# A change to a kernel

A Trainium2 kernel in raw Bass for eight cores. Each change is traced through the code before it is run; then its result is given, and at the end why.

## The inputs

From the reference program:

~~~python
kernel_name = 'mk_dlrm_tower_d1_rec_r8_34e5f5'
~~~

The reference program's inputs, by name, type and shape, before any split over the cores:

~~~text
dense_ctx: float32 [1024, 16]
ids: int32 [1024, 39]
tbl_0: float32 [12500, 16]
tbl_1: float32 [125000, 16]
tbl_2: float32 [1250, 16]
tbl_3: float32 [125000, 16]
tbl_4: float32 [12500, 16]
tbl_5: float32 [125000, 16]
tbl_6: float32 [125000, 16]
tbl_7: float32 [1000, 16]
tbl_8: float32 [1250, 16]
tbl_9: float32 [12500, 16]
tbl_10: float32 [12500, 16]
tbl_11: float32 [1000, 16]
tbl_12: float32 [1000, 16]
tbl_13: float32 [125000, 16]
tbl_14: float32 [125000, 16]
tbl_15: float32 [125000, 16]
tbl_16: float32 [1000, 16]
tbl_17: float32 [125000, 16]
tbl_18: float32 [1250, 16]
tbl_19: float32 [1000, 16]
tbl_20: float32 [125000, 16]
tbl_21: float32 [1000, 16]
tbl_22: float32 [1250, 16]
tbl_23: float32 [12500, 16]
tbl_24: float32 [125000, 16]
tbl_25: float32 [125000, 16]
tbl_26: float32 [1250, 16]
tbl_27: float32 [1000, 16]
tbl_28: float32 [1250, 16]
tbl_29: float32 [12500, 16]
tbl_30: float32 [125000, 16]
tbl_31: float32 [1250, 16]
tbl_32: float32 [125000, 16]
tbl_33: float32 [1000, 16]
tbl_34: float32 [125000, 16]
tbl_35: float32 [1000, 16]
tbl_36: float32 [1000, 16]
tbl_37: float32 [12500, 16]
tbl_38: float32 [12500, 16]
W_top1: float32 [272, 512]
b_top1: float32 [512]
W_top2: float32 [512, 256]
b_top2: float32 [256]
W_top3: float32 [256, 1]
L0_rec_W1: float32 [128, 39, 39]
L0_rec_b1: float32 [128]
L0_rec_W2: float32 [128, 128, 39]
L0_rec_b2: float32 [128]
~~~

## The kernel

This version passes the check below.

~~~python
from contextlib import ExitStack
import numpy as np
import concourse.bass as bass
from concourse import mybir
F32 = mybir.dt.float32
F32R = mybir.dt.float32r
I32 = mybir.dt.int32
U32 = mybir.dt.uint32
U8 = mybir.dt.uint8
ALU = mybir.AluOpType
ACT = mybir.ActivationFunctionType
AX_X = mybir.AxisListType.X
CORES = 8
P = 128
BANK = 512
J = 3
FIRST_TILES = (1, 1, 2)
RING = 5
DVE_BANKS = (2, 5, 8)
def shapes(rows, M, D):
    per_tile = P // D
    tiles = list(FIRST_TILES)
    tiles += [J] * ((rows // per_tile - sum(tiles)) // J)
    gathers = [(n * per_tile + J - 1) // J for n in tiles]
    assert sum(tiles) * per_tile == rows and tiles[-1] == J
    return gathers, tiles
def build(nc, a, y_out_dram):
    M, D, S = a["M"], a["D"], a["S"]
    H1, H2 = a["W_top1"].shape[1], a["W_top2"].shape[1]
    DC = a["dense"].shape[0]
    ROWS = a["dense"].shape[1]
    gathers, tiles = shapes(ROWS, M, D)
    NGR, NT = len(gathers), sum(tiles)
    JM = J * M
    SHIFTS = (M + 1) // 2
    CH = (SHIFTS + J - 1) // J
    LAST_ROWS = (SHIFTS - J * (CH - 1)) * M
    PIECES = [(0, CH // 2), (CH // 2, CH - 1), (CH - 1, CH)]
    NP = len(PIECES)
    MB = BANK // S
    NQ = (M + MB - 1) // MB
    per_tile = P // D
    dve_banks = list(DVE_BANKS)
    act_banks = [q for q in range(NQ) if q not in dve_banks]
    NA, NV = len(act_banks), len(dve_banks)
    gather0 = [sum(gathers[:g]) for g in range(NGR)]
    tile0 = [sum(tiles[:g]) for g in range(NGR)]
    group_of = [g for g in range(NGR) for _ in range(tiles[g])]
    width = [J * n * D for n in gathers]
    used = [n * P for n in tiles]
    WIDE = max(used)
    AB = MB * NA - (MB * NQ - M)
    BLOCKS = AB + 1
    assert act_banks[-1] == NQ - 1 and (NA, NV, AB) == (7, 3, 27)
    assert NQ == 2 * RING and S == P and BANK % used[0] == 0
    FIRST_GATHERS = 12
    GATHERS = {(t, v): 2 if t < 4 and v < 2 else 1 for t in range(8) for v in range(3)}
    def pool_adds(t):
        return 1 if t < 4 else 3
    def pool_steps(t):
        return sum(pool_adds(n) for n in range(t))
    def fold_adds(t):
        return 7 if pool_adds(t) == 1 else 6
    def fold_steps(t):
        return sum(fold_adds(n) for n in range(t))
    def fields(q):
        return range(MB * q, min(MB * q + MB, M))
    def piece_rows(n):
        return JM if n < NP - 1 else LAST_ROWS
    with ExitStack() as ctx:
        def sb(name, shape, dt=F32):
            return ctx.enter_context(nc.sbuf_tensor(name, shape, dt))
        def sem(name):
            return ctx.enter_context(nc.semaphore(name))
        y_bank = ctx.enter_context(nc.psum_tensor("y_bank", [P, RING, BANK], F32))
        x1_bank = ctx.enter_context(nc.psum_tensor("x1_bank", [P, BANK], F32))
        x0_bank = ctx.enter_context(nc.psum_tensor("x0_bank", [P, BANK], F32))
        p2_bank = ctx.enter_context(nc.psum_tensor("p2_bank", [P, BANK], F32))
        circle = [nc.dram_tensor(f"circle{g}", [2 * M, width[g]], F32, kind="Internal").ap() for g in range(NGR)]
        idx_parts = sb("idx_parts", [JM, 2, sum(gathers)], I32)
        sel_raw = sb("sel_raw", [JM, CH + 1, JM], U8)
        sel = sb("sel", [JM, CH + 1, JM], F32R)
        row_mask = sb("row_mask", [JM, J])
        apart = sb("apart", [JM, J, gathers[0] * D])
        apart_high = sb("apart_high", [JM, J, gathers[0] * D], F32R)
        apart_low = sb("apart_low", [JM, J, gathers[0] * D], F32R)
        idx = sb("idx", [JM, sum(gathers)], I32)
        emb = sb("emb", [JM, sum(gathers) * D])
        near = sb("near", [JM, 2, WIDE])
        pairs = sb("pairs", [JM, 2, CH, WIDE])
        w1_parts = sb("w1_parts", [JM, 2, CH, S])
        w1_sum, w1_other = w1_parts[:, 0], w1_parts[:, 1]
        w2_high = sb("w2_high", [P, M * S], F32R)
        w2_low = sb("w2_low", [P, M * S], F32R)
        ident = sb("ident", [M, M])
        row_sum = sb("row_sum", [P, per_tile])
        b1_col = sb("b1_col", [P, 1])
        x0 = sb("x0", [P, 2, J * M])
        x1_full = sb("x1_full", [P, 2, WIDE])
        x1_high = sb("x1_high", [P, 2, WIDE], F32R)
        x1_low = sb("x1_low", [P, 2, WIDE], F32R)
        scaled = sb("scaled", [P, 2, BLOCKS, S])
        w2_raw = sb("w2_raw", [P, M * S])
        x2 = sb("x2", [P, 2, S])
        p1 = sb("p1", [P, ROWS])
        p2 = sb("p2", [P, ROWS])
        dense = sb("dense", [DC, ROWS])
        wt1 = sb("wt1", [P, 2, H1])
        wt1_dense = sb("wt1_dense", [DC, H1])
        wt2 = sb("wt2", [P, H1 // P, H2])
        wt3 = sb("wt3", [P, H2 // P])
        bt1 = sb("bt1", [P, H1 // P])
        bt2 = sb("bt2", [P, H2 // P])
        h1 = sb("h1", [P, H1 // P, ROWS])
        h2 = sb("h2", [P, H2 // P, ROWS])
        y_row = sb("y_row", [1, ROWS])
        idx_in = sem("idx_in")
        idx_ready = sem("idx_ready")
        gathered = [sem(f"gathered{g}") for g in range(NGR)]
        circle_out = [sem(f"circle_out{g}") for g in range(NGR)]
        pairs_in = [sem(f"pairs_in{g}") for g in range(NGR)]
        small_in = sem("small_in")
        w1_in = sem("w1_in")
        sel_in = sem("sel_in")
        sel_rounded = sem("sel_rounded")
        apart_step = sem("apart_step")
        apart_split = sem("apart_split")
        spread = sem("spread")
        near_copied = sem("near_copied")
        w2_in = [sem(f"w2_in{n}") for n in range(NQ // 2)]
        mask_in = sem("mask_in")
        top_in = sem("top_in")
        w1_step = sem("w1_step")
        w2_rounded = sem("w2_rounded")
        w2_split = sem("w2_split")
        paired = sem("paired")
        x0_turned = sem("x0_turned")
        x0_copied = sem("x0_copied")
        l1_done = sem("l1_done")
        x1_rounded = sem("x1_rounded")
        x1_split = sem("x1_split")
        p1_reduced = sem("p1_reduced")
        y_for_act = sem("y_for_act")
        y_for_dve = sem("y_for_dve")
        act_scaled = sem("act_scaled")
        dve_read = sem("dve_read")
        fold_step = sem("fold_step")
        pool_added = sem("pool_added")
        folded = sem("folded")
        p2_summed = sem("p2_summed")
        p2_copied = sem("p2_copied")
        top_sum = sem("top_sum")
        h1_by_act = sem("h1_by_act")
        h1_by_dve = sem("h1_by_dve")
        h2_by_act = sem("h2_by_act")
        h2_by_dve = sem("h2_by_dve")
        y_copied = sem("y_copied")
        y_out = sem("y_out")
        block = ctx.enter_context(nc.Block())
        SMALL = 16 * 5
        TOP = 16 * 7
        CHUNK_BANKS = (CH + 1) * used[0] // BANK
        SUM_AFTER = 1
        h1_banks = [x1_bank[:, 0:ROWS], x0_bank[:, 0:ROWS], y_bank[:, 1, 0:ROWS], y_bank[:, 2, 0:ROWS]]
        h2_banks = [y_bank[:, 0, 0:ROWS], y_bank[:, 3, 0:ROWS]]
        out_bank = y_bank[0:1, RING - 1, 0:ROWS]
        def w2_cols(q):
            return slice(q * BANK, q * BANK + S * len(fields(q)))
        def w2_to_low(engine, q):
            cols = w2_cols(q)
            engine.wait_ge(w2_rounded, q + 1)
            return engine.tensor_tensor(w2_low[:, cols], w2_raw[:, cols], w2_high[:, cols].bitcast(F32), ALU.subtract)
        def bank_blocks(n):
            return slice(MB * n, MB * n + len(fields(act_banks[n])))
        def form_pairs(engine, g, n):
            c0, c1 = PIECES[n]
            rows = piece_rows(n)
            out = pairs[0:rows, g % 2, c0:c1, 0:used[g]]
            if g == 0:
                engine.wait_ge(near_copied, 1)
                engine.wait_ge(spread, CHUNK_BANKS)
                far = y_bank[0:rows, 0:CHUNK_BANKS, :].rearrange("p b n -> p (b n)")
                far = far.rearrange("p (c n) -> p c n", n=used[0])[:, 1 + c0:1 + c1, :]
            else:
                engine.wait_ge(pairs_in[g], 16 * 2 * J)
                far = out
            base = near[0:rows, g % 2, 0:used[g]].unsqueeze(1).to_broadcast([rows, c1 - c0, used[g]])
            return engine.tensor_tensor(out, far, base, ALU.mult)
        IN_FIRST = {"pe": {-1: {5: [0, 1], 6: [2, 3], 7: [4, 5], 8: ["x0", 6]}},
                    "act": {-1: {5: ["maps"]}},
                    "dve": {-1: {1: [0, 1, 2], 2: ["x0", "maps"]}}}
        IN_ONE = {"pe": {-1: {3: [0], 4: [1], 5: [2], 6: [3], 7: [4, 5], 8: ["x0", 6]}},
                  "act": {-1: {5: ["maps"]}},
                  "dve": {-1: {0: [0], 1: [1, 2], 2: ["x0", "maps"]}}}
        IN_TWO = {"pe": {-2: {4: [0], 6: [1], 8: [2], 9: [3]}, -1: {0: ["x0"], 1: [4], 2: [5], 3: [6]}},
                  "act": {-1: {3: ["maps"]}},
                  "dve": {-2: {0: [0], 1: [1], 2: [2]}, -1: {1: ["x0", "maps"]}}}
        IN_THREE = {"pe": {-3: {2: [0], 4: [1], 7: [2]}, -2: {2: [3], 4: [4], 7: [5]}, -1: {0: ["x0"], 2: [6]}},
                    "act": {-1: {3: ["maps"]}},
                    "dve": {-4: {2: [0]}, -3: {2: [1]}, -2: {2: [2]}, -1: {1: ["x0", "maps"]}}}
        PLANS = {1: IN_FIRST, 2: IN_ONE, 3: IN_TWO}
        def planned(engine, t, place):
            found = []
            for g in range(1, NGR):
                plan = PLANS.get(g, IN_THREE)[engine]
                found += [(g, task) for task in plan.get(t - tile0[g], {}).get(place, [])]
            return found
        @block.sync
        def _(sp):
            sp.dma_start(idx_parts[:, :, :], a["idx"]).then_inc(idx_in, 16)
            sp.dma_start(sel_raw[:, :, :], a["sel"]).then_inc(sel_in, 16)
            sp.dma_start(row_mask[:, :], a["row_mask"]).then_inc(mask_in, 16)
            sp.dma_start(ident[:, :], a["ident"]).then_inc(small_in, 16)
            sp.dma_start(b1_col[:, :], a["b1"]).then_inc(small_in, 16)
            sp.dma_start(row_sum[:, :], a["row_sum"]).then_inc(small_in, 16)
            for n in range(2):
                sp.dma_start(scaled[:, n, AB, :], a["b2"].to_broadcast([P, S])).then_inc(small_in, 16)
            for g in range(1, NGR):
                n = gathers[g] * D
                sp.wait_ge(gathered[g], 16 * gathers[g])
                for j in range(J):
                    src = emb[j * M:(j + 1) * M, gather0[g] * D:gather0[g] * D + n]
                    dst = circle[g][:, j * n:(j + 1) * n].rearrange("(r f) c -> f r c", f=M)
                    sp.dma_start(dst, src.unsqueeze(1).to_broadcast([M, 2, n])).then_inc(circle_out[g], 16)
                sp.wait_ge(circle_out[g], 16 * J)
                if g >= 2:
                    sp.wait_ge(l1_done, g - 1)
                    sp.wait_ge(x0_turned, g - 1)
                for j in range(J):
                    chunks = CH if (CH - 1) * J + j < SHIFTS else CH - 1
                    rows = circle[g][j:j + M, 0:used[g]]
                    shifted = bass.AP(rows.tensor, rows.offset,
                                      [[width[g], M], [J * width[g], chunks], [1, used[g]]])
                    sp.dma_start(pairs[j * M:(j + 1) * M, g % 2, 0:chunks, 0:used[g]], shifted).then_inc(pairs_in[g], 16)
                    sp.dma_start(near[j * M:(j + 1) * M, g % 2, 0:used[g]],
                                 circle[g][0:M, 0:used[g]]).then_inc(pairs_in[g], 16)
                if g == 3:
                    sp.dma_start(dense[:, :], a["dense"]).then_inc(top_in, 16)
                    sp.dma_start(wt1_dense[:, :], a["W_top1"][2 * P:2 * P + DC, :]).then_inc(top_in, 16)
                    sp.dma_start(wt1[:, :, :], a["W_top1"][0:2 * P, :].rearrange("(c p) n -> p c n", p=P)).then_inc(top_in, 16)
                    sp.dma_start(wt2[:, :, :], a["W_top2"].rearrange("(c p) n -> p c n", p=P)).then_inc(top_in, 16)
                    sp.dma_start(wt3[:, :], a["W_top3"]).then_inc(top_in, 16)
                    sp.dma_start(bt1[:, :], a["b_top1"]).then_inc(top_in, 16)
                    sp.dma_start(bt2[:, :], a["b_top2"]).then_inc(top_in, 16)
            sp.wait_ge(y_copied, 1)
            sp.dma_start(y_out_dram, y_row[:, :]).then_inc(y_out, 16)
            sp.wait_ge(y_out, 16)
        @block.gpsimd
        def _(pool):
            def gather(begin, end):
                for n in range(begin, end):
                    g = [g for g in range(NGR) if n >= gather0[g]][-1]
                    pool.indirect_dma_start(emb[:, n * D:(n + 1) * D], None, a["table"],
                                            bass.IndirectOffsetOnAxis(ap=idx[:, n:n + 1].bitcast(U32), axis=0)
                                            ).then_inc(gathered[g], 16)
            pool.wait_ge(idx_in, 16)
            pool.tensor_tensor(idx[:, :], idx_parts[:, 0, :], idx_parts[:, 1, :], ALU.add).then_inc(idx_ready, 1)
            pool.wait_ge(idx_ready, 1)
            def add_bank(t, n):
                pool.wait_ge(act_scaled, NA * t + 5 + n)
                if n:
                    pool.wait_ge(pool_added, pool_steps(t) + n)
                pool.tensor_tensor(scaled[:, t % 2, 12:16, :], scaled[:, t % 2, 12:16, :],
                                   scaled[:, t % 2, 16 + 4 * n:20 + 4 * n, :], ALU.add).then_inc(pool_added, 1)
            def add_last(t, n):
                pool.wait_ge(act_scaled, NA * t + 3 + n)
                if n:
                    pool.wait_ge(pool_added, pool_steps(t) + n)
                pool.tensor_tensor(scaled[:, t % 2, 4:8, :], scaled[:, t % 2, 4:8, :],
                                   scaled[:, t % 2, 8 + 4 * n:12 + 4 * n, :], ALU.add).then_inc(pool_added, 1)
            done = FIRST_GATHERS
            gather(0, done)
            for t in range(NT):
                for v in range(NV):
                    pool.wait_ge(y_for_dve, NV * t + v + 1)
                    if v < 2 and t and pool_adds(t - 1) == 3:
                        pool.wait_ge(fold_step, fold_steps(t - 1) + 1 + v)
                        add_bank(t - 1, v + 1)
                    elif v == 2 and t < NT - 1:
                        if t:
                            pool.wait_ge(folded, t)
                        add_bank(t, 0)
                    gather(done, done + GATHERS.get((t, v), 0))
                    done += GATHERS.get((t, v), 0)
            for n in range(3):
                add_last(NT - 1, n)
            assert done == sum(gathers)
        @block.tensor
        def _(pe):
            def turn_x0(g):
                if g == 0:
                    pe.wait_ge(small_in, SMALL)
                    pe.wait_ge(near_copied, 1)
                else:
                    pe.wait_ge(pairs_in[g], 16 * 2 * J)
                    pe.wait_ge(x0_copied, g)
                for u in range(tiles[g]):
                    mm = pe.transpose(x0_bank[:, u * M:(u + 1) * M], near[0:M, g % 2, u * P:(u + 1) * P], ident[:, :])
                mm.then_inc(x0_turned, 1)
            def spread_x0():
                pe.wait_ge(sel_rounded, 1)
                pe.wait_ge(apart_split, 1)
                for c in range(CH + 1):
                    begin = c * used[0] % BANK
                    dst = y_bank[0:JM, c * used[0] // BANK, begin:begin + used[0]]
                    for part, last in (apart_low, False), (apart_high, True):
                        mm = pe.matmul(dst, sel[:, c, :], part[:, :, :].rearrange("p j n -> p (j n)")[:, 0:used[0]],
                                       start=not last, stop=last)
                    if (c + 1) * used[0] % BANK == 0:
                        mm.then_inc(spread, 1)
            def layer1(g, c):
                if c == 0 and g:
                    pe.wait_ge(x1_rounded, g)
                n = [n for n in range(NP) if PIECES[n][0] <= c < PIECES[n][1]][0]
                if c == PIECES[n][0]:
                    pe.wait_ge(paired, NP * g + n + 1)
                rows = piece_rows(n)
                mm = pe.matmul(x1_bank[:, 0:used[g]], w1_sum[0:rows, c, :], pairs[0:rows, g % 2, c, 0:used[g]],
                               start=(c == 0), stop=(c == CH - 1))
                if c == CH - 1:
                    mm.then_inc(l1_done, 1)
            def layer2(t, q):
                g = group_of[t]
                u = t - tile0[g]
                if u == 0 and q == 0:
                    if g == 0:
                        pe.wait_ge(x1_rounded, 1)
                    else:
                        pe.wait_ge(x1_split, g)
                if t == 0:
                    pe.wait_ge(w2_in[q // 2], 16)
                if t == 1:
                    pe.wait_ge(w2_split, q + 1)
                before, n_t = (q - RING, t) if q >= RING else (q + RING, t - 1)
                if n_t >= 0:
                    if before in act_banks:
                        pe.wait_ge(act_scaled, NA * n_t + act_banks.index(before) + 1)
                    else:
                        pe.wait_ge(dve_read, NV * n_t + dve_banks.index(before) + 1)
                n = S * len(fields(q))
                cols = slice(BANK * q, BANK * q + n)
                high = x1_high[:, g % 2, u * P:(u + 1) * P]
                low = x1_low[:, g % 2, u * P:(u + 1) * P]
                dst = y_bank[:, q % RING, 0:n]
                if t == 0:
                    mm = pe.matmul(dst, x1_full[:, 0, 0:P], w2_raw[:, cols], start=True, stop=True)
                else:
                    pe.matmul(dst, low, w2_high[:, cols], start=True, stop=False)
                    pe.matmul(dst, high, w2_low[:, cols], start=False, stop=False)
                    mm = pe.matmul(dst, high, w2_high[:, cols], start=False, stop=True)
                mm.then_inc(y_for_act if q in act_banks else y_for_dve, 1)
            def sum_rows(t):
                pe.wait_ge(folded, t + 1)
                pe.matmul(p2_bank[:, t * per_tile:(t + 1) * per_tile], x2[:, t % 2, :], row_sum[:, :],
                          start=True, stop=True).then_inc(p2_summed, 1)
            spread_x0()
            turn_x0(0)
            pe.wait_ge(w1_step, 2)
            for c in range(CH):
                layer1(0, c)
            for t in range(NT):
                for q in range(NQ):
                    layer2(t, q)
                    for g, task in planned("pe", t, q):
                        if task == "x0":
                            turn_x0(g)
                        else:
                            layer1(g, task)
                    if q == SUM_AFTER and t >= 2:
                        sum_rows(t - 2)
            pe.wait_ge(top_in, TOP)
            pe.wait_ge(p1_reduced, NGR)
            for c in range(H1 // P):
                cols = slice(c * P, (c + 1) * P)
                if c == 2:
                    sum_rows(NT - 2)
                    pe.wait_ge(act_scaled, NA * NT)
                pe.matmul(h1_banks[c], wt1_dense[:, cols], dense[:, :], start=True, stop=False)
                pe.matmul(h1_banks[c], wt1[:, 0, cols], p1[:, :], start=False, stop=False)
            sum_rows(NT - 1)
            pe.wait_ge(p2_copied, 1)
            for c in range(H1 // P):
                cols = slice(c * P, (c + 1) * P)
                pe.matmul(h1_banks[c], wt1[:, 1, cols], p2[:, :], start=False, stop=True).then_inc(top_sum, 1)
            for c in range(H2 // P):
                for k in range(H1 // P):
                    if c == 0:
                        pe.wait_ge(h1_by_dve if k % 2 else h1_by_act, k // 2 + 1)
                    mm = pe.matmul(h2_banks[c], wt2[:, k, c * P:(c + 1) * P], h1[:, k, :], start=(k == 0), stop=(k == H1 // P - 1))
                mm.then_inc(top_sum, 1)
            for k in range(H2 // P):
                pe.wait_ge(h2_by_dve if k % 2 else h2_by_act, k // 2 + 1)
                mm = pe.matmul(out_bank, wt3[:, k:k + 1], h2[:, k, :], start=(k == 0), stop=(k == H2 // P - 1))
            mm.then_inc(top_sum, 1)
        @block.scalar
        def _(act):
            def scale(t, n):
                q, g = act_banks[n], group_of[t]
                u = t - tile0[g]
                if n == 0:
                    if u == 0:
                        act.wait_ge(x0_copied, g + 1)
                    if t >= 2:
                        act.wait_ge(folded, t - 1)
                act.wait_ge(y_for_act, NA * t + n + 1)
                for k, m in enumerate(fields(q)):
                    ins = act.activation(scaled[:, t % 2, MB * n + k, :], y_bank[:, q % RING, k * S:(k + 1) * S],
                                         ACT.Copy, scale=x0[:, g % 2, u * M + m:u * M + m + 1])
                ins.then_inc(act_scaled, 1)
            def first_maps(g):
                act.wait_ge(l1_done, g + 1)
                if g >= 2:
                    act.wait_ge(p1_reduced, g - 1)
                ins = act.activation(x1_full[:, g % 2, 0:used[g]], x1_bank[:, 0:used[g]], ACT.Relu, bias=b1_col[:, 0:1])
                if g == 0:
                    ins.then_inc(x1_rounded, 1)
                    return
                act.activation(x1_high[:, g % 2, 0:used[g]], x1_bank[:, 0:used[g]],
                               ACT.Relu, bias=b1_col[:, 0:1]).then_inc(x1_rounded, 1)
            def w2_to_high(q):
                cols = w2_cols(q)
                act.wait_ge(w2_in[q // 2], 16)
                act.activation(w2_high[:, cols], w2_raw[:, cols], ACT.Copy).then_inc(w2_rounded, 1)
            act.dma_start(w1_parts[:, :, :, :], a["w1"]).then_inc(w1_in, 16)
            act.wait_ge(sel_in, 16)
            act.activation(sel[:, :, :], sel_raw[:, :, :], ACT.Copy).then_inc(sel_rounded, 1)
            act.wait_ge(gathered[0], 16 * gathers[0])
            for n in range(NQ // 2):
                cols = slice(2 * BANK * n, min(2 * BANK * (n + 1), M * S))
                act.dma_start(w2_raw[:, cols], a["w2"][:, cols]).then_inc(w2_in[n], 16)
            act.wait_ge(spread, 1)
            act.activation(near[:, 0, 0:used[0]], y_bank[0:JM, 0, 0:used[0]], ACT.Copy).then_inc(near_copied, 1)
            for q in range(3):
                w2_to_high(q)
            act.wait_ge(small_in, SMALL)
            first_maps(0)
            for q in range(3, 5):
                w2_to_high(q)
            for t in range(NT):
                for n in range(NA):
                    scale(t, n)
                    if t == 0 and n < 5:
                        w2_to_high(5 + n)
                    for g, task in planned("act", t, n):
                        assert task == "maps"
                        first_maps(g)
            act.wait_ge(p2_summed, NT)
            act.activation(p2[:, :], p2_bank[:, 0:ROWS], ACT.Copy).then_inc(p2_copied, 1)
            for c in range(0, H1 // P, 2):
                act.wait_ge(top_sum, c + 1)
                act.activation(h1[:, c, :], h1_banks[c], ACT.Relu, bias=bt1[:, c:c + 1]).then_inc(h1_by_act, 1)
            act.wait_ge(top_sum, H1 // P + 1)
            act.activation(h2[:, 0, :], h2_banks[0], ACT.Relu, bias=bt2[:, 0:1]).then_inc(h2_by_act, 1)
            act.wait_ge(top_sum, H1 // P + H2 // P + 1)
            act.activation(y_row[:, :], out_bank, ACT.Copy).then_inc(y_copied, 1)
        @block.vector
        def _(dve):
            def macs(t, v):
                g, q = group_of[t], dve_banks[v]
                u = t - tile0[g]
                dve.wait_ge(act_scaled, NA * t + v + 1)
                dve.wait_ge(y_for_dve, NV * t + v + 1)
                slot = 0 if t == NT - 1 else MB * v
                if t == NT - 1 and v:
                    dve.wait_ge(dve_read, NV * t + v)
                for n in range(MB):
                    m = MB * q + n
                    mine = scaled[:, t % 2, slot + n, :]
                    ins = dve.scalar_tensor_tensor(out=mine, in0=y_bank[:, q % RING, n * S:(n + 1) * S],
                                                   scalar=x0[:, g % 2, u * M + m:u * M + m + 1], in1=mine,
                                                   op0=ALU.mult, op1=ALU.add)
                ins.then_inc(dve_read, 1)
            def add_blocks(t, first, other, n):
                mine = scaled[:, t % 2, first:first + n, :]
                return dve.tensor_tensor(mine, mine, scaled[:, t % 2, other:other + n, :], ALU.add)
            def fold_early(t):
                dve.wait_ge(dve_read, NV * (t + 1))
                add_blocks(t, 0, 6, 6).then_inc(fold_step, 1)
            def fold_late(t):
                dve.wait_ge(fold_step, fold_steps(t) + 1)
                if pool_adds(t) == 1:
                    dve.wait_ge(act_scaled, NA * (t + 1))
                    add_blocks(t, 0, 20, 6).then_inc(fold_step, 1)
                else:
                    add_blocks(t, 0, 3, 3).then_inc(fold_step, 1)
            def fold_end(t):
                dve.wait_ge(pool_added, pool_steps(t + 1))
                if pool_adds(t) == 1:
                    steps = [(12, 26, 2), (0, 12, 4), (0, 3, 3), (0, 1, 1), (0, 2, 1)]
                else:
                    steps = [(0, 12, 3), (0, 15, 1), (0, 1, 1), (0, 2, 1)]
                for n, (first, other, wide) in enumerate(steps):
                    dve.wait_ge(fold_step, fold_steps(t) + 2 + n)
                    add_blocks(t, first, other, wide).then_inc(fold_step, 1)
                to_map(t, fold_steps(t + 1))
            def fold_last(t):
                dve.wait_ge(pool_added, pool_steps(t + 1))
                dve.wait_ge(act_scaled, NA * t + 6)
                add_blocks(t, 20, 4, 4).then_inc(fold_step, 1)
                dve.wait_ge(dve_read, NV * (t + 1))
                dve.wait_ge(fold_step, fold_steps(t) + 1)
                add_blocks(t, 0, 20, 4).then_inc(fold_step, 1)
                dve.wait_ge(act_scaled, NA * (t + 1))
                for n, (other, wide) in enumerate([(24, 4), (2, 2), (1, 1)]):
                    dve.wait_ge(fold_step, fold_steps(t) + 2 + n)
                    add_blocks(t, 0, other, wide).then_inc(fold_step, 1)
                to_map(t, fold_steps(t) + 5)
            def to_map(t, steps):
                dve.wait_ge(fold_step, steps)
                if t >= 2:
                    dve.wait_ge(p2_summed, t - 1)
                dve.tensor_scalar(x2[:, t % 2, :], scaled[:, t % 2, 0, :], 0.0, None, ALU.max).then_inc(folded, 1)
            def copy_x0(g):
                dve.wait_ge(x0_turned, g + 1)
                if g >= 2:
                    dve.wait_ge(act_scaled, NA * (tile0[g - 2] + tiles[g - 2]))
                dve.tensor_copy(x0[:, g % 2, 0:tiles[g] * M], x0_bank[:, 0:tiles[g] * M]).then_inc(x0_copied, 1)
            def maps_to_low(g):
                dve.wait_ge(x1_rounded, g + 1)
                dve.tensor_tensor(x1_low[:, g % 2, 0:used[g]], x1_full[:, g % 2, 0:used[g]],
                                  x1_high[:, g % 2, 0:used[g]].bitcast(F32), ALU.subtract).then_inc(x1_split, 1)
            def sum_p1(g):
                rows = slice(tile0[g] * per_tile, (tile0[g] + tiles[g]) * per_tile)
                dve.tensor_reduce(p1[:, rows], x1_full[:, g % 2, 0:used[g]].rearrange("p (b d) -> p b d", d=D),
                                  AX_X, ALU.add).then_inc(p1_reduced, 1)
            dve.wait_ge(w1_in, 16)
            dve.memset(w1_other[0:M, 0, :], 0.0).then_inc(w1_step, 1)
            dve.wait_ge(w1_step, 1)
            dve.tensor_tensor(w1_sum, w1_sum, w1_other, ALU.add).then_inc(w1_step, 1)
            dve.wait_ge(mask_in, 16)
            dve.wait_ge(gathered[0], 16 * gathers[0])
            n = gathers[0] * D
            together = emb[:, 0:n].unsqueeze(1).to_broadcast([JM, J, n])
            mask = row_mask[:, :].unsqueeze(2).to_broadcast([JM, J, n])
            dve.tensor_tensor(apart[:, :, :], together, mask, ALU.mult).then_inc(apart_step, 1)
            dve.tensor_tensor(apart_high[:, :, :], together, mask, ALU.mult).then_inc(apart_step, 1)
            dve.wait_ge(apart_step, 2)
            dve.tensor_tensor(apart_low[:, :, :], apart[:, :, :], apart_high[:, :, :].bitcast(F32),
                              ALU.subtract).then_inc(apart_split, 1)
            for n in range(NP):
                form_pairs(dve, 0, n).then_inc(paired, 1)
            copy_x0(0)
            for q in range(4):
                w2_to_low(dve, q).then_inc(w2_split, 1)
            for t in range(NT):
                for v in range(NV):
                    macs(t, v)
                    if t == 0:
                        for q in range(4 + 2 * v, 6 + 2 * v):
                            w2_to_low(dve, q).then_inc(w2_split, 1)
                    for g, task in planned("dve", t, v):
                        if task == "x0":
                            copy_x0(g)
                        elif task == "maps":
                            maps_to_low(g)
                        else:
                            form_pairs(dve, g, task).then_inc(paired, 1)
                    if t and v == 0:
                        fold_late(t - 1)
                    elif t and v == 1:
                        fold_end(t - 1)
                    elif v == 2 and t < NT - 1:
                        fold_early(t)
                if t == tile0[group_of[t]]:
                    sum_p1(group_of[t])
            fold_last(NT - 1)
            for c in range(1, H1 // P, 2):
                dve.wait_ge(top_sum, c + 1)
                dve.tensor_scalar(h1[:, c, :], h1_banks[c], bt1[:, c:c + 1], 0.0,
                                  ALU.add, ALU.max).then_inc(h1_by_dve, 1)
            dve.wait_ge(top_sum, H1 // P + 2)
            dve.tensor_scalar(h2[:, 1, :], h2_banks[1], bt2[:, 1:2], 0.0,
                              ALU.add, ALU.max).then_inc(h2_by_dve, 1)
def kernel(**inputs):
    import concourse.bacc as bacc
    from concourse.bass_utils import run_bass_kernel_spmd
    ids = np.ascontiguousarray(inputs["ids"])
    dense = np.ascontiguousarray(inputs["dense_ctx"])
    W1 = np.ascontiguousarray(inputs["L0_rec_W1"])
    W2 = np.ascontiguousarray(inputs["L0_rec_W2"])
    tables = [np.ascontiguousarray(inputs[f"tbl_{n}"]) for n in range(ids.shape[1])]
    M, D, S = ids.shape[1], tables[0].shape[1], W1.shape[0]
    rows = ids.shape[0] // CORES
    gathers, tiles = shapes(rows, M, D)
    per_tile = P // D
    shifts = (M + 1) // 2
    chunks = (shifts + J - 1) // J
    start = np.cumsum([0] + [t.shape[0] for t in tables[:-1]]).astype(np.int32)
    idx_base = np.ascontiguousarray(np.repeat(np.tile(start, J)[:, None], sum(gathers), axis=1))
    part_h = np.tile(np.arange(M), J)
    part_k = np.repeat(np.arange(J), M)
    h = part_h[:, None] + np.zeros((1, chunks), np.int64)
    k = part_k[:, None] + J * np.arange(chunks)[None, :]
    m = (h + k) % M
    wanted = np.concatenate([part_h[None, :], m.T], axis=0)
    sel = (part_h[:, None, None] == wanted[None, :, :]).astype(np.uint8)
    arrays = {
        "table": np.concatenate(tables, axis=0),
        "sel": sel,
        "row_mask": (part_k[:, None] == np.arange(J)[None, :]).astype(np.float32),
        "w1": np.stack([W1[:, h, m].transpose(1, 2, 0), W1[:, m, h].transpose(1, 2, 0)], axis=1),
        "w2": np.ascontiguousarray(W2.transpose(1, 2, 0)).reshape(S, M * S),
        "ident": np.eye(M, dtype=np.float32),
        "row_sum": np.repeat(np.eye(per_tile, dtype=np.float32), D, axis=0),
        "b1": np.ascontiguousarray(inputs["L0_rec_b1"]).reshape(S, 1),
        "b2": np.ascontiguousarray(inputs["L0_rec_b2"]).reshape(1, S),
        "W_top1": np.ascontiguousarray(inputs["W_top1"]),
        "W_top2": np.ascontiguousarray(inputs["W_top2"]),
        "W_top3": np.ascontiguousarray(np.ascontiguousarray(inputs["W_top3"]).reshape(-1, P).T),
        "b_top1": np.ascontiguousarray(np.ascontiguousarray(inputs["b_top1"]).reshape(-1, P).T),
        "b_top2": np.ascontiguousarray(np.ascontiguousarray(inputs["b_top2"]).reshape(-1, P).T),
    }
    def by_gather(part):
        groups, begin = [], 0
        for n_gathers, n_tiles in zip(gathers, tiles):
            block = part[begin:begin + J * n_gathers].reshape(J, n_gathers, M)
            groups.append(block.transpose(0, 2, 1).reshape(J * M, n_gathers))
            begin += n_tiles * per_tile
        return np.stack([np.concatenate(groups, axis=1), idx_base], axis=1)
    in_maps = []
    for core in range(CORES):
        mine = slice(core * rows, (core + 1) * rows)
        in_maps.append({**arrays, "idx": by_gather(ids[mine]), "dense": np.ascontiguousarray(dense[mine].T)})
    nc = bacc.Bacc("TRN2", target_bir_lowering=False, num_devices=CORES)
    aps = {"M": M, "D": D, "S": S}
    for name, array in in_maps[0].items():
        aps[name] = nc.dram_tensor(f"in_{name}", array.shape, mybir.dt.from_np(array.dtype), kind="ExternalInput").ap()
    out = nc.dram_tensor("y", (1, rows), F32, kind="ExternalOutput").ap()
    build(nc, aps, out)
    res = run_bass_kernel_spmd(nc, [{f"in_{name}": array for name, array in each.items()} for each in in_maps], core_ids=list(range(CORES)))
    return np.concatenate([res.results[c]["y"].reshape(rows, 1) for c in range(CORES)], axis=0)
~~~

## The check

Each version is built for the chip and then run in the instruction-level simulator with its race detector on. The run must end, and the outputs must be finite and agree with the reference within bounds. A version can fail by a data race, a semaphore race, a deadlock, NaN or inf, wrong values, a read of memory that it has not written, or a refusal by the build. The simulator fills memory that was never written with NaN and refuses most reads of bytes that still belong to an earlier tile.

## Change 1, to the kernel above

~~~diff
--- before.py
+++ after.py
@@ -262,12 +262,11 @@
                     pool.wait_ge(pool_added, pool_steps(t) + n)
                 pool.tensor_tensor(scaled[:, t % 2, 12:16, :], scaled[:, t % 2, 12:16, :],
                                    scaled[:, t % 2, 16 + 4 * n:20 + 4 * n, :], ALU.add).then_inc(pool_added, 1)
-            def add_last(t, n):
-                pool.wait_ge(act_scaled, NA * t + 3 + n)
-                if n:
-                    pool.wait_ge(pool_added, pool_steps(t) + n)
+            def add_last(t):
+                pool.wait_ge(folded, t)
+                pool.wait_ge(act_scaled, NA * t + 3)
                 pool.tensor_tensor(scaled[:, t % 2, 4:8, :], scaled[:, t % 2, 4:8, :],
-                                   scaled[:, t % 2, 8 + 4 * n:12 + 4 * n, :], ALU.add).then_inc(pool_added, 1)
+                                   scaled[:, t % 2, 8:12, :], ALU.add).then_inc(pool_added, 1)
             done = FIRST_GATHERS
             gather(0, done)
             for t in range(NT):
@@ -282,8 +281,7 @@
                         add_bank(t, 0)
                     gather(done, done + GATHERS.get((t, v), 0))
                     done += GATHERS.get((t, v), 0)
-            for n in range(3):
-                add_last(NT - 1, n)
+            add_last(NT - 1)
             assert done == sum(gathers)
         @block.tensor
         def _(pe):
@@ -494,15 +492,12 @@
                     add_blocks(t, first, other, wide).then_inc(fold_step, 1)
                 to_map(t, fold_steps(t + 1))
             def fold_last(t):
-                dve.wait_ge(pool_added, pool_steps(t + 1))
-                dve.wait_ge(act_scaled, NA * t + 6)
-                add_blocks(t, 20, 4, 4).then_inc(fold_step, 1)
+                dve.wait_ge(pool_added, pool_steps(t) + 1)
                 dve.wait_ge(dve_read, NV * (t + 1))
-                dve.wait_ge(fold_step, fold_steps(t) + 1)
-                add_blocks(t, 0, 20, 4).then_inc(fold_step, 1)
+                add_blocks(t, 0, 12, 8).then_inc(fold_step, 1)
                 dve.wait_ge(act_scaled, NA * (t + 1))
-                for n, (other, wide) in enumerate([(24, 4), (2, 2), (1, 1)]):
-                    dve.wait_ge(fold_step, fold_steps(t) + 2 + n)
+                for n, (other, wide) in enumerate([(20, 8), (4, 4), (2, 2), (1, 1)]):
+                    dve.wait_ge(fold_step, fold_steps(t) + 1 + n)
                     add_blocks(t, 0, other, wide).then_inc(fold_step, 1)
                 to_map(t, fold_steps(t) + 5)
             def to_map(t, steps):
~~~

### Trace

1. The diff, hunk by hunk.
   - Hunk 1: `add_last(t, n)` becomes `add_last(t)`. It gains `pool.wait_ge(folded, t)`, keeps one `act_scaled` wait (`NA * t + 3`), and does a single add of `scaled` blocks 8:12 into 4:8 with one `pool_added` increment.
   - Hunk 2: the three-trip loop at the end of the Pool program becomes one call, `add_last(NT - 1)`.
   - Hunk 3: `fold_last` on the Vector engine. The `pool_added` target drops to `pool_steps(t) + 1`. The wait `act_scaled >= NA * t + 6` goes, and so does the wait `fold_step >= fold_steps(t) + 1` before the second add. The adds become 0:8 += 12:20, 0:8 += 20:28, 0:4 += 4:8, 0:2 += 2:4 and 0 += 1. Buffer: `scaled[:, t % 2]`. Semaphores: `pool_added`, `act_scaled`, `dve_read`, `fold_step`.

2. Sizes. S = P = 128 gives MB = 512 // 128 = 4. The asserts give NQ = 10, NA = 7, NV = 3 and AB = 27. From AB = 4·7 − (40 − M), M = 39. `dve_banks` is [2, 5, 8] and `act_banks` is [0, 1, 3, 4, 6, 7, 9]. In `scale(t, n)` the Scalar engine writes blocks 4n to 4n+3: n=0 gives 0-3, n=1 gives 4-7, n=2 gives 8-11, n=3 gives 12-15, n=4 gives 16-19, n=5 gives 20-23 and n=6 gives 24-26 (bank 9 has three fields). Block 27 is the bias, loaded by `sp.dma_start(scaled[:, n, AB, :], ...)`. `act_scaled` reaches 7t + n + 1 after step n.

3. Is the sum still complete? For t = NT − 1, `slot = 0`, so all three `macs` accumulate into blocks 0-3. Pool folds 8-11 into 4-7. Vector then folds 12-19 into 0-7, 20-27 into 0-7, 4-7 into 0-3, 2-3 into 0-1, and 1 into 0. Each of the 28 blocks is counted once, bias included. The largest slice ends at 28 = BLOCKS, so nothing is out of bounds. The arithmetic closes.

4. Do the `fold_step` counts fit? With F = `fold_steps(t)`, the first add brings the count to F+1. The loop waits for F+1, F+2, F+3, F+4 and raises it to F+5. `to_map(t, fold_steps(t) + 5)` waits for F+5. Each add waits for the one before it, which the Trainium skill requires for a read after a write on the Vector engine, since its drain is no visibility fence. The count closes at F+5.

5. Can the Pool hang, or miss its input? `folded` reaches t in `to_map(t - 1)`, called from `fold_end(NT - 2)` at v = 1 of the last tile. That waits for `pool_added >= pool_steps(NT - 1)`, met by Pool's `add_bank(NT - 2, n)` calls, which stand before `add_last` in Pool's program. Nothing the Vector engine needs before that point comes from `add_last`. Pool's wait of 7t + 3 covers n = 0, 1, 2, hence blocks 0-11. Its operands 4:8 and 8:12 are therefore written, and the last tile's macs touch only 0-3. One increment brings `pool_added` to `pool_steps(t) + 1`, matching Vector's new target. Both operands are SBUF, legal for Pool. Closed, without deadlock.

6. What orders the first Vector add? The line is `add_blocks(t, 0, 12, 8)`: it reads and writes blocks 0-7 and reads blocks 12-19. The waits before it are `pool_added >= pool_steps(t) + 1` and `dve_read >= NV * (t + 1)`. Blocks 0-3 are ordered by `dve_read`, since the third macs has finished, and each macs in the last tile waits for the previous one. Blocks 4-7 are ordered by `pool_added`.

7. Blocks 12-19 are written by the Scalar engine at n = 3 and n = 4, so they need `act_scaled` at 7t + 4 and 7t + 5. The question: do the waits of step 6 imply that through another engine?
   - Through Pool: `add_last` waits for 7t + 3 and for `folded >= t`. `folded` at t concerns tile t − 1. This gives at most 7t + 3.
   - Through Vector's own earlier waits: `macs(t, v)` waits for `act_scaled >= NA * t + v + 1`, at most 7t + 3 at v = 2.
   - Through TensorE: macs at v = 2 waits for `y_for_dve >= 3t + 3`, raised by the matmul of bank 8. Before it, `layer2(t, q)` waits for bank q − 5: q=5 for bank 0 (7t+1), q=6 for bank 1 (7t+2), q=7 for bank 2 (`dve_read`), q=8 for bank 3, index 2, hence 7t + 3. The wait for bank 4, 7t + 4, belongs to q = 9, after the bank 8 matmul.
   
   Every path stops at 7t + 3. Even the n = 3 write is unordered, and n = 4 too.

8. Is there an order the other way, with the Scalar writes held until after the read? `scale(t, 3)` waits only for `y_for_act >= 7t + 4`; its `folded >= t - 1` wait stands at n = 0. Nothing there waits for `fold_step` of the last tile. So Scalar writes and the Vector read of blocks 12-19 are unordered in both directions. The next line, `dve.wait_ge(act_scaled, NA * (t + 1))`, would cover them, but it stands after the add. In the removed code, the wait `act_scaled >= NA * t + 6` and Pool's waits of 7t + 4 and 7t + 5 covered these blocks.

9. Do the remaining places hold? The 20:28 add comes after the wait for 7(t + 1), which covers blocks 20-26, and block 27 was loaded before the first tile through `small_in`, which the Scalar engine waits for. `x2` and `folded` in `to_map` are unaltered. `pool_steps(NT)` is no longer awaited anywhere, so the two missing Pool increments leave no wait unmet.

10. What would a schedule where the read comes early return? The half `t % 2` still holds tile t − 2's scaled values or its folded remainders, which are finite. So the consequence would be wrong values if the read wins, and possibly right values if the Scalar engine is ahead. The missing order exists on either timing, so the race comes first.

11. Weighing. Sum coverage, semaphore totals and liveness all close. The one fault is the 12:20 read in `fold_last`, which lost its `act_scaled` wait while Pool's waits that formerly covered blocks 12-19 went as well. It is independent of timing as an ordering defect, and the race detector is expected to report a Scalar write against a Vector read in `scaled`. Wrong values rank second, as merely possible. Forecast: a data race.

Verdict before the run: it fails with a data race (chance of passing: 4 in 100).

### Result

The version failed with a data race.

~~~text
RaceCondition: Single-core race (core 0)
READ(scaled) without proper synchronization with prior op WRITE(scaled) which is Activation instruction #449, but this READ is only synchronized with Activation instructions through #448.
Prior Instruction I-1905 : ACT Activation wait:S[y_for_act]>=109 out=[dt.float32@scaled_set+5120:[[7168, 128], [1, 128]]] in=[dt.float32@y_bank_set+2048:[[2560, 128], [1, 128]], 0, dt.float32@x0_set+94:[[234, 128], [1, 1]], 0] func=ActivationFunctionType.Copy 
Current Instruction I-2590 : DVE TensorTensor wait:S[dve_read]>=48 out=[dt.float32@scaled_set+3584:[[7168, 128], [1, 1024]]] in=[dt.float32@scaled_set+3584:[[7168, 128], [1, 1024]], dt.float32@scaled_set+5120:[[7168, 128], [1, 1024]]] op=AluOpType.add  update:S[fold_step]++1
~~~

## Trying a fix

Step 7 found this fault. Tile 15 gives `y_for_act` 109 = 7·15 + 4, and offset 5120 = 3584 + 12·128 is block 12; `dve_read` 48 = 3·16. The Vector add needs both bank writes, so `act_scaled >= NA * t + 5` must precede it.

~~~diff
--- before.py
+++ after.py
@@ -494,4 +494,5 @@
             def fold_last(t):
                 dve.wait_ge(pool_added, pool_steps(t) + 1)
+                dve.wait_ge(act_scaled, NA * t + 5)
                 dve.wait_ge(dve_read, NV * (t + 1))
                 add_blocks(t, 0, 12, 8).then_inc(fold_step, 1)
~~~

The count 7·15 + 5 = 110 covers the Scalar writes of blocks 12-15 and 16-19, so the add of 12:20 is ordered. No `scale` of the last tile waits for `fold_last`, so no deadlock arises. Later `act_scaled` increments come from the same engine after the counted ones. Blocks 20-27 keep the wait for 112. `fold_step` and `pool_added` totals stay as traced. The residual risk is an overlooked ordering elsewhere, and it is small. Chance of passing: 95 in 100.

The patched version passed the check.

The patched version passed, which confirms that this wait was the missing order; it was not run on a chip. It cures the fault without excess: 7t + 5 is the smallest count that covers blocks 12-19, and banks 7 and 9 may still be scaled during the add. The single Pool add and the wide Vector adds stay. The only overlap given up is the add beside the writes that it reads.

## Why change 1 failed

The deciding rule, from the code and the Trainium skill's architecture overview, is that engines run independently and only semaphores order them. Before the change, Pool's `add_last` read blocks 12-15 and 16-19 behind its waits of 7t+4 and 7t+5, and `fold_last` waited for all its additions. On a chip the unordered add could read old data; not run.

The trace in hindsight. Step 7 decided it: it followed Pool, Vector and TensorE and found that each stops at 7t+3. Step 8 holds too: it found no order the other way and placed the covering wait after the add. Step 1 lists the wait `fold_step >= fold_steps(t) + 1` before the second add as gone, which is wrong of the wait: only its separate line went, and the loop's first trip now makes the same wait, as step 4 counts it. The patched version's pass agrees with the block coverage of step 3, the `fold_step` counts of step 4 and the single Pool add of step 5, which it leaves unaltered. Step 10's possible wrong values were not seen, because the detector stopped first; the patched version's wait removes that risk too.

To carry over. When a reduction moves from one engine to another, list for each block it reads the producer's count, and check that the new reader is ordered after each of them, by its own wait or by a chain of waits through another engine, because the old reader's waits leave with it.
